# A change to a kernel

A Trainium2 kernel in raw Bass. Each change is traced through the code before it is run; then its result is given, and at the end why.

## The inputs

From the reference program:

~~~python
kernel_name = 'mk_gnn_resnorm_d4_gnn_r8_b8fc40'
~~~

The reference program's inputs, by name, type and shape:

~~~text
x: float32 [12500, 64]
src: int32 [200000]
dst: int32 [200000]
edge_attr_32: float32 [200000, 32]
edge_attr_64: float32 [200000, 64]
edge_attr_64_n2: float32 [200000, 64]
edge_attr_64_n3: float32 [200000, 64]
L0_gnn_Wq: float32 [64, 64]
L0_gnn_bq: float32 [64]
L0_gnn_Wk: float32 [64, 64]
L0_gnn_bk: float32 [64]
L0_gnn_Wv: float32 [64, 64]
L0_gnn_bv: float32 [64]
L0_gnn_Ws: float32 [64, 64]
L0_gnn_bs: float32 [64]
L0_gnn_Wg: float32 [192, 1]
L0_gnn_bg: float32 [1]
L0_gnn_ln_g: float32 [64]
L0_gnn_ln_b: float32 [64]
L0_gnn_prelu_a: float32 []
L1_gnn_W: float32 [64, 128]
L1_gnn_attn_l: float32 [2, 64]
L1_gnn_attn_r: float32 [2, 64]
L1_gnn_bn_gamma: float32 [64]
L1_gnn_bn_beta: float32 [64]
L2_gnn_W_msg: float32 [128, 64]
L2_gnn_W_q: float32 [128, 64]
L2_gnn_W_k: float32 [128, 64]
L2_gnn_W_out: float32 [64, 64]
L2_gnn_gamma: float32 [64]
L2_gnn_beta: float32 [64]
L3_gnn_msg_w1: float32 [2, 96, 64]
L3_gnn_msg_b1: float32 [2, 64]
L3_gnn_msg_w2: float32 [2, 64, 64]
L3_gnn_msg_b2: float32 [2, 64]
L3_gnn_upd_w1: float32 [128, 64]
L3_gnn_upd_b1: float32 [64]
L3_gnn_upd_w2: float32 [64, 64]
L3_gnn_upd_b2: float32 [64]
~~~

## The kernel

This version passes the check below. Parts that the changes do not touch are left out, as marked.

~~~python
from contextlib import ExitStack
import numpy as np
import concourse.bass as bass
from concourse import mybir
F32 = mybir.dt.float32
I32 = mybir.dt.int32
U32 = mybir.dt.uint32
ALU = mybir.AluOpType
ACT = mybir.ActivationFunctionType
AX = mybir.AxisListType
P = 128
J = 28
G = 7
QUAD = 4
FD = 64
# ... lines 16 to 27 left out
def bcast(ap, axis, n):
    a = ap.unsqueeze(axis)
    shape = list(a.shape)
    shape[axis] = n
    return a.to_broadcast(shape)
class Program:
    def __init__(self, nc, ins, out, n_nodes, ctx):
# ... lines 35 to 37 left out
        self.nodes_pp = ins["x"].shape[0] // P
        self.n_edges = P * self.edges_pp
        self.n_rows = P * self.nodes_pp
        self.chunks = self.edges_pp // J
        self.groups = self.nodes_pp // G
# ... lines 43 to 59 left out
        self.x = keep("x_now", [P, self.nodes_pp, FD])
        self.aux = keep("aux_now", [P, self.nodes_pp, FD])
        self.same = keep("same", [P, self.edges_pp])
        self.pen = keep("pen", [P, self.edges_pp])
        self.node = keep("node_number", [P, self.nodes_pp])
        self.end_index = keep("end_index", [P, self.nodes_pp + 2 * G], U32)
        self.start_ix = keep("start_ix", [P, self.nodes_pp], U32)
        self.first_src = keep("first_src", [P, 3 * J], U32)
        self.live = keep("live", [P, self.nodes_pp])
        self.real = keep("real", [P, self.nodes_pp])
        self.degree = keep("degree", [P, self.nodes_pp])
        self.x_share = keep("x_share", [P, self.nodes_pp])
        self.mean_share = keep("mean_share", [P, self.nodes_pp])
        self.bias_share = keep("bias_share", [P, self.nodes_pp])
        self.skip_gate = keep("skip_gate", [P, self.nodes_pp])
# ... lines 75 to 120 left out
def setup_phase(p, sems):
    nc, ins = p.nc, p.ins
    Q, T = p.find_rows // P, p.nodes_pp
# ... lines 124 to 236 left out
def search_phase(p, sems):
    nc, ins = p.nc, p.ins
    W, T, groups = p.find_cols, p.nodes_pp, p.groups
# ... lines 240 to 243 left out
    with ExitStack() as ctx:
# ... lines 245 to 348 left out
        def _(e):
# ... lines 350 to 360 left out
            def ends_of(g):
# ... lines 362 to 364 left out
                e.tensor_tensor(compared[:, :, :], picked[:, of, :], bcast(node_ps[:, now], 2, W), ALU.is_le)
# ... lines 366 to 368 left out
            def take(u):
# ... lines 370 to 374 left out
                biased = lambda out, k, m: e.tensor_tensor(
                    out, made[:, :, k * FD:m * FD], bcast(p.b_nodes[:, k * FD:m * FD], 1, 2 * n), ALU.add)
# ... lines 377 to 381 left out
                biased(p.aux[:, rows, :], 3, 4)
# ... lines 383 to 417 left out
            e.tensor_tensor(p.degree[:, :], ends[:, :], starts[:, :], ALU.subtract)
# ... lines 419 to 426 left out
            e.tensor_scalar(p.x_share[:, :], p.live[:, :], -1.0, 2.0, ALU.mult, ALU.add)
# ... lines 428 to 435 left out
            e.tensor_copy(att_wide[:, :, :], bcast(p.att_cols[:, 0:2], 2, P)).then_inc(to_pe, 1)
# ... lines 437 to 441 left out
            e.tensor_tensor(p.gate_b[:, :], wg[:, FD:2 * FD], wg[:, 2 * FD:3 * FD], ALU.subtract)
# ... lines 443 to 457 left out
            b2 = p.param["L3_gnn_msg_b2"]
            e.tensor_tensor(p.msg_bias[:, :], b2[:, 0:FD], b2[:, FD:], ALU.add)
            for g in range(0, T, 2 * G):
                gated = compared.rearrange("p t w -> p (t w)")[:, 0:2 * G * FD].rearrange("p (t f) -> p t f", f=FD)
                e.tensor_tensor(gated, p.aux[:, g:g + 2 * G, :], bcast(p.gate_a[:, :], 1, 2 * G), ALU.mult)
# ... lines 463 to 538 left out
class EdgePhase:
    def __init__(self, p, layer, ctx, gather_from, gather_into, parts=1, gathered=None):
# ... lines 541 to 548 left out
        self.ps = lambda n, s: ctx.enter_context(nc.psum_tensor(f"{tag}_{n}", s, F32))
# ... lines 550 to 676 left out
    def running_softmax(self, e, i, b):
# ... lines 678 to 682 left out
        e.tensor_tensor(self.weight_arg[:, :, :], score, peak[:, :, 1:], ALU.subtract)
        e.tensor_tensor(self.lag, peak[:, :, 0:J], bcast(self.pen_now, 1, h), ALU.add)
        e.drain()
        e.tensor_tensor(self.decay_arg[:, :, :], self.lag, peak[:, :, 1:], ALU.subtract).then_inc(self.to_exp, 1)
    def exponentials(self, e, i, b, decay):
        e.wait_ge(self.to_exp, at(i, 2, 1 + b))
        rows = decay.shape[2]
        e.activation(self.weight, self.weight_arg[:, :, :], ACT.Exp).then_inc(self.weighed, 1)
        e.activation(self.weights(b), self.weight_arg[:, :, :], ACT.Exp)
        for n in range(self.heads):
            last = e.activation(decay[:, n, :, 1:], bcast(self.decay_arg[:, n, :], 1, rows), ACT.Exp)
# ... lines 694 to 725 left out
class Chained:
    def __init__(self, ph, peaks_ps, turned_ps, sums_ps):
        self.ph, self.h, self.d, self.n = ph, ph.heads, ph.depth, ph.summed_rows
# ... lines 729 to 745 left out
        ph = self.ph
# ... lines 747 to 758 left out
    def vector(self, e):
        ph, p, h, n = self.ph, self.ph.p, self.h, self.n
# ... lines 761 to 767 left out
        e.tensor_copy(self.wide[:, :, :], bcast(ph.peak[1][:, :, J], 2, P))
        e.drain().then_inc(self.to_pe, 1)
        e.wait_ge(self.from_pe, 1)
        e.tensor_tensor(self.wide[:, :, :], self.peaks_ps, bcast(p.chain_pen[:, :], 1, h), ALU.add)
# ... lines 772 to 774 left out
        e.tensor_tensor(self.wide[:, :, :], self.wide[:, :, :], bcast(self.reach[:, :], 2, P), ALU.subtract)\
# ... lines 776 to 782 left out
        e.tensor_tensor(self.scale[:, 0, :], self.reach[:, :], self.top[:, :], ALU.subtract)
        e.tensor_tensor(self.scale[:, 1, :], own_peak, self.top[:, :], ALU.subtract).then_inc(self.to_exp, 1)
# ... lines 785 to 788 left out
        e.tensor_tensor(by_head(self.part[:, :]), by_head(self.sums_ps), bcast(self.scale[:, 0, :], 2, self.d + 1),
                        ALU.mult)
        e.tensor_tensor(own, own, bcast(self.scale[:, 1, :], 2, self.d + 1), ALU.mult)
# ... lines 792 to 816 left out
def edge_phase_0(p):
    nc = p.nc
    rows = 17
    with ExitStack() as ctx:
        tiles = p.qv_tiles
        ph = EdgePhase(p, 0, ctx, p.qv_table, lambda b, j: tiles[b][:, j, :], J // QUAD, p.qv_gathered)
# ... lines 823 to 827 left out
        decay = ph.ps("decay", [P, 4, 512])[:, :, 0:rows * (J + 1)].rearrange("p h (f j) -> p h f j", f=rows)
# ... lines 829 to 832 left out
        ph.split = 2 * rows
# ... lines 834 to 837 left out
        def _(e):
            e.wait_ge(p.k_first, 16)
            e.wait_ge(p.k_sent, 16 * p.nodes_pp)
# ... lines 841 to 848 left out
        def _(e):
            e.memset(k_rows[:, :, 0], 0.0)
            e.memset(mask[:, :, 0], 0.0)
            e.memset(decay[:, :, :, 0], 0.0)
            e.drain().then_inc(k_used, 1)
            ph.clear_carries(e)
            def chunks(i):
                for b in (0, 1):
# ... lines 857 to 883 left out
                    for n in range(4):
                        e.tensor_tensor(ph.values(b)[:, n, :, :], v[:, n, :, :], bcast(ph.weight[:, n, :], 1, 16),
# ... lines 886 to 888 left out
                    for n in range(4):
                        last = ph.scan_rows(e, b, rows * n, rows, decay[:, n, :, :])
# ... lines 891 to 903 left out
        def _(e):
            def turn_k(i, b, k):
# ... lines 906 to 908 left out
                e.activation(mask[:, :, 1:], bcast(same, 1, 16), ACT.Copy)
# ... lines 910 to 913 left out
            with e.Fori(0, ph.rounds - 1) as i:
                for b in (0, 1):
                    ph.exponentials(e, i, b, decay)
# ... lines 917 to 920 left out
            ph.exponentials(e, i, 0, decay)
            turn_k(i, 1, 1)
            ph.lay_out(e, i, 0)
            ph.exponentials(e, i, 1, decay)
# ... lines 925 to 927 left out
def edge_phase_1(p):
    nc = p.nc
    rows = 17
    with ExitStack() as ctx:
        g = [ctx.enter_context(nc.sbuf_tensor(f"g{b}", [P, J, FD], F32)) for b in (0, 1)]
        ph = EdgePhase(p, 1, ctx, p.x_tables[0], lambda b, j: g[b][:, j, :], J // QUAD)
# ... lines 934 to 937 left out
        decay = ph.ps("decay", [P, 2, 512])[:, :, 0:rows * (J + 1)].rearrange("p h (f j) -> p h f j", f=rows)
# ... lines 939 to 945 left out
        ph.split = FD + 1 + 17
# ... lines 947 to 957 left out
        def _(e):
            ph.clear_carries(e)
            e.memset(decay[:, :, :, 0], 0.0)
# ... lines 961 to 967 left out
            with e.Fori(0, ph.rounds) as i:
                for b in (0, 1):
# ... lines 970 to 973 left out
                    e.tensor_tensor(product[:, :, :, :], bcast(g[b][:, :, :], 2, 2),
                                    bcast(attn_l, 1, J), ALU.mult)
# ... lines 976 to 988 left out
                    for n in range(2):
                        e.tensor_tensor(ph.values(b)[:, n, :, :], rows_now, bcast(ph.weight[:, n, :], 1, FD),
# ... lines 991 to 993 left out
                    for n in range(2):
                        first = n * (FD + 1)
                        last = ph.scan_rows(e, b, first, 17, decay[:, n, :, :])
                        if n == 1:
                            last.then_inc(ph.part_summed, 1)
                        for part in range(3):
                            ph.scan_rows(e, b, first + 17 + 16 * part, 16, decay[:, n, :, :])
# ... lines 1001 to 1007 left out
        def _(e):
# ... lines 1009 to 1014 left out
            with e.Fori(0, ph.rounds - 1) as i:
                for b in (0, 1):
                    ph.exponentials(e, i, b, decay)
# ... lines 1018 to 1020 left out
            ph.exponentials(e, i, 0, decay)
            lay_bond(i, 1, 1)
            ph.lay_out(e, i, 0)
            ph.exponentials(e, i, 1, decay)
            ph.lay_out_first(e)
            chained.scalar(e)
def edge_phase_2(p):
# ... lines 1028 to 1031 left out
    with ExitStack() as ctx:
        se = [ctx.enter_context(nc.sbuf_tensor(f"se{b}", [P, J, P], F32)) for b in (0, 1)]
        ph = EdgePhase(p, 2, ctx, p.x_tables[1], lambda b, j: se[b][:, j, 0:FD], quads)
# ... lines 1035 to 1043 left out
        decay = ph.in_bank(rows * (J + 1)).rearrange("p (h f j) -> p h f j", h=1, f=rows)
        qo_ps = ctx.enter_context(nc.psum_tensor("qo_ps", [P, 2, P], F32))
        ps = lambda n: ctx.enter_context(nc.psum_tensor(n, [P, QUAD, P], F32))
# ... lines 1047 to 1056 left out
        ph.split = 3 * rows
# ... lines 1058 to 1076 left out
                for j in range(QUAD):
                    e.transpose(se_ps[u][:, j, :], se[b][:, QUAD * c + j, :], p.ident[:, :])
                for s, tile in enumerate((qr, qe)):
                    for half in range(2):
                        j = QUAD * c + 2 * half
                        last = e.transpose(q_ps[u][:, 2 * s + half, :],
                                           tile[b][:, j:j + 2, :].rearrange("p a f -> p (a f)"), p.ident[:, :])
                last.then_inc(turned, 1)
                if c == quads - 1:
                    e.drain().then_inc(ph.rows_free[b], 1)
                    e.drain().then_inc(ph.attr_free[b], 1)
            def multiply(i, b, c):
                n = b * quads + c
                u = n % 2
                e.wait_ge(moved, at(i, per, n + 3))
                e.wait_ge(taken, at(i, per, n + 2))
                e.wait_ge(scored, at(i, per, n + 1))
                for j in range(QUAD):
                    e.matmul(mk_ps[u][:, j, :], se_t[u][:, j, :], p.w2_mk[:, :], start=True, stop=True)
                for half in range(2):
                    e.matmul(qo_ps[:, half, :], q_t[u][:, half, :], p.w2_qr[:, :], start=True, stop=False)
                    last = e.matmul(qo_ps[:, half, :], q_t[u][:, 2 + half, :], p.w2_qe[:, :],
                                    start=False, stop=True)
                last.then_inc(multiplied, 1)
            with e.Fori(0, ph.rounds) as i:
                for b in (0, 1):
                    ph.wait_attrs(e, i, b, 3)
                    e.wait_ge(joined, at(i, 2, b + 1))
                    turn(i, b, 0)
                    for c in range(quads):
                        if c + 1 < quads - 1:
                            turn(i, b, c + 1)
                        multiply(i, b, c)
                        if c + 1 == quads - 1:
                            turn(i, b, c + 1)
            chained.tensor(e)
        @block.scalar
        def _(e):
            e.sem_inc(moved, 2)
            e.sem_inc(taken, 2)
            def move(i, b, c):
                n = b * quads + c
                u = n % 2
                e.wait_ge(turned, at(i, per, n + 1))
                e.wait_ge(multiplied, at(i, per, n + 1))
                e.activation(se_t[u][:, :, :], se_ps[u][:, :, :], ACT.Copy)
                e.activation(q_t[u][:, :, :], q_ps[u][:, :, :], ACT.Copy).then_inc(moved, 1)
            def take(i, b, c):
                n = b * quads + c
                u = n % 2
                e.wait_ge(multiplied, at(i, per, n + 3))
                e.wait_ge(scored, at(i, per, n + 1))
                e.activation(q_now[u][:, :, :], qo_ps[:, :, :].rearrange("p a (c f) -> p (a c) f", c=2),
                             ACT.Copy)
                e.activation(msg[:, QUAD * c:QUAD * (c + 1), :], mk_ps[u][:, :, 0:FD], ACT.Copy)\
                    .then_inc(taken, 1)
            def chunk(i, b, before):
                e.wait_ge(ph.rows_free[b], at(i, 1, 1))
                ph.wait_attrs(e, i, b, 3)
                e.activation(se[b][:, :, FD:], eh[b][:, :, :], ACT.Copy).then_inc(joined, 1)
                move(i, b, 0)
                e.wait_ge(msg_free, at(i, 2, b + 1))
                for c in range(quads):
                    if c + 1 < quads - 1:
                        move(i, b, c + 1)
                    take(i, b, c)
                    if c + 1 == quads - 1:
                        move(i, b, c + 1)
                    if c == 3 and before:
                        ph.lay_out(e, *before)
                ph.exponentials(e, i, b, decay)
            chunk(0, 0, None)
            with e.Fori(0, ph.rounds - 1) as i:
                chunk(i, 1, (i, 0))
                chunk(i + 1, 0, (i, 1))
            i = ph.rounds - 1
            chunk(i, 1, (i, 0))
            ph.lay_out_first(e)
            chained.scalar(e)
        @block.vector
# ... lines 1157 to 1164 stand in the diff
                e.tensor_tensor(product[:, 0:n, :], bcast(p.param["L2_gnn_beta"][:, :], 1, n),
                                bcast(p.live[:, now], 2, FD), ALU.mult)
                e.drain()
                e.tensor_tensor(p.aux[:, now, :], p.aux[:, now, :], product[:, 0:n, :], ALU.add)
                e.drain()
            e.sem_inc(msg_free, 1)
            with e.Fori(0, ph.rounds) as i:
                for b in (0, 1):
                    for c in range(quads):
                        n = b * quads + c
                        u = n % 2
                        e.wait_ge(taken, at(i, per, n + 3))
                        now = slice(QUAD * c, QUAD * (c + 1))
                        e.tensor_tensor(product[:, now, :], mk_ps[u][:, :, FD:], q_now[u][:, :, :], ALU.mult)
                        e.scalar_tensor_tensor(msg[:, now, :], mk_ps[u][:, :, 0:FD], 0.01, msg[:, now, :],
                                               ALU.mult, ALU.max).then_inc(scored, 1)
                        e.drain()
                        e.tensor_reduce(score[:, 0, now], product[:, now, :], AX.X, ALU.add)
                    e.drain()
                    e.tensor_scalar(ph.score, score[:, :, :], 0.125, None, ALU.mult)
                    ph.carry_values(e, i, b)
                    ph.running_softmax(e, i, b)
                    ph.wait_decay(e, i, b)
                    e.tensor_tensor(ph.values(b)[:, 0, :, :], msg[:, :, :].rearrange("p j d -> p d j"),
                                    bcast(ph.weight[:, 0, :], 1, FD), ALU.mult)
                    e.drain().then_inc(msg_free, 1)
                    for part in range(5):
                        last = ph.scan_rows(e, b, rows * part, rows, decay[:, 0, :, :])
                        if part == 2:
                            last.then_inc(ph.part_summed, 1)
                    e.drain().then_inc(ph.summed, 1)
            ph.lay_out_rest(e)
            chained.vector(e)
def edge_phase_3(p):
    nc = p.nc
    quads = J // QUAD
    per = 2 * quads
    K = 97
    with ExitStack() as ctx:
        comb = [ctx.enter_context(nc.sbuf_tensor(f"comb{b}", [P, J, K], F32)) for b in (0, 1)]
        ph = EdgePhase(p, 3, ctx, p.x_tables[2], lambda b, j: comb[b][:, j, 0:FD], quads)
        ea = [ph.sb(f"ea{b}", [P, J, 32]) for b in (0, 1)]
        comb_t = [ph.sb(f"comb_t{u}", [K, QUAD, P]) for u in (0, 1)]
        mask = ph.in_bank(16 * (J + 1)).rearrange("p (f j) -> p f j", f=16)
        ps = lambda n: ctx.enter_context(nc.psum_tensor(n, [P, QUAD, P], F32))
        t_ps = [ps(f"t_ps{u}") for u in (0, 1)]
        h_ps = [ps(f"h_ps{u}") for u in (0, 1)]
        joined = ph.sem("joined")
        turned = ph.sem("turned")
        moved = ph.sem("moved")
        multiplied = ph.sem("multiplied")
        taken = ph.sem("taken")
        ph.split = 5 * 16
        chained = Chained(ph, None, None, t_ps[0].rearrange("p n f -> p (n f)"))
        block = ctx.enter_context(nc.Block(no_gpsimd_drain=True))
        @block.sync
        def _(e):
            ph.sync(e, [([t[:, :, :] for t in ea], p.ins["edge_attr_32"])])
        @block.gpsimd
        def _(e):
            ph.gpsimd(e)
            chained.gpsimd(e)
        @block.tensor
        def _(e):
            e.sem_inc(multiplied, 2)
            def turn(i, b, c):
                n = b * quads + c
                ph.wait_part(e, i, b, c)
                e.wait_ge(moved, at(i, per, n + 1))
                for j in range(QUAD):
                    last = e.transpose(t_ps[n % 2][0:K, j, :], comb[b][:, QUAD * c + j, :], p.ident[:, :])
                last.then_inc(turned, 1)
                if c == quads - 1:
                    e.drain().then_inc(ph.rows_free[b], 1)
            def multiply(i, b, c):
                n = b * quads + c
                e.wait_ge(moved, at(i, per, n + 3))
                e.wait_ge(taken, at(i, per, n + 1))
                for j in range(QUAD):
                    last = e.matmul(h_ps[n % 2][:, j, :], comb_t[n % 2][:, j, :], p.w3_hidden[:, :],
# ... lines 1245 to 1295 left out
        def _(e):
            ph.clear_carries(e)
            e.memset(mask[:, :, 0], 0.0)
            with e.Fori(0, ph.rounds) as i:
                for b in (0, 1):
                    ph.carry_values(e, i, b)
                    e.tensor_copy(mask[:, :, 1:], bcast(p.same[:, rows_of(i, b, J)], 1, 16))
# ... lines 1303 to 1311 left out
class NodePhase:
    def __init__(self, p, layer, ctx):
        nc = p.nc
        self.p, self.layer, self.groups = p, layer, p.groups
        T = p.nodes_pp
# ... lines 1317 to 1319 left out
        self.ps = lambda n, s: ctx.enter_context(nc.psum_tensor(f"{tag}_{n}", s, F32))
# ... lines 1321 to 1325 left out
        self.share = self.small(T * max(h, 1)).rearrange("p (t h) -> p t h", h=max(h, 1))
        self.mean, self.inverse = self.small(T), self.small(T)
        self.finished, self.out = self.sem("finished"), self.sem("out")
    def small(self, n):
        if self.room < n:
            self.bank, self.room = self.ps(f"small{self.banks}", [P, 512]), 512
            self.banks += 1
        self.room -= n
        return self.bank[:, 512 - self.room - n:512 - self.room]
    def now(self, g):
        return slice(g * G, (g + 1) * G)
    def gather(self, e):
        for t in range(self.p.nodes_pp):
# ... lines 1339 to 1347 left out
    def shares(self, e, g, heads, depth):
# ... lines 1349 to 1352 left out
        e.tensor_tensor(share[:, now, :], share[:, now, :], bcast(self.p.live[:, now], 2, heads), ALU.mult)
        e.drain()
        return rows[:, :, :, 0:depth]
class Norm:
    def __init__(self, ph, name, square):
        self.ph, self.square = ph, square
# ... lines 1359 to 1372 left out
    def act_root(self, e, g, eps):
        var = self.ph.var[:, self.ph.now(g)]
        e.wait_ge(self.to_root, g + 1)
        e.activation(var, var, ACT.Sqrt, bias=eps, scale=1.0 / FD).then_inc(self.from_root, 1)
    def scale(self, e, g, a):
# ... lines 1378 to 1381 left out
        e.tensor_tensor(a, a, bcast(self.ph.inverse[:, now], 2, FD), ALU.mult)
# ... lines 1383 to 1397 left out
def centre(e, a, mean):
# ... lines 1399 to 1402 left out
    e.tensor_tensor(a, a, bcast(mean, 2, FD), ALU.subtract)
# ... lines 1404 to 1406 left out
        self.ph, self.wide, self.cols = ph, wide, cols
# ... lines 1408 to 1438 left out
    def __init__(self, ph, name, banks=None):
        self.ph = ph
# ... lines 1441 to 1468 left out
def node_phase_0(p):
    nc = p.nc
    T, groups = p.nodes_pp, p.groups
    with ExitStack() as ctx:
        ph = NodePhase(p, 0, ctx)
        share, inverse_gate = ph.share, ph.small(T)
        gate_b, ln_g, ln_b = ph.small(FD), ph.small(FD), ph.small(FD)
# ... lines 1476 to 1518 left out
        def _(e):
            eps = p.eps[:, 0:1]
            def sigmoid(g):
                a = gate[:, ph.now(g)]
                e.wait_ge(to_exp, g + 1)
                e.activation(a, a, ACT.Exp, bias=p.gate_bias[:, 0:1], scale=-1.0).then_inc(from_exp, 1)
# ... lines 1525 to 1536 left out
        def _(e):
# ... lines 1538 to 1540 left out
            def aggregate(g):
# ... lines 1542 to 1545 left out
                e.tensor_tensor(a.rearrange("p t (h d) -> p t h d", h=4), values,
                                bcast(share[:, now, :], 3, 16), ALU.mult)
                e.drain()
                e.tensor_tensor(d, a, bcast(gate_b, 1, G), ALU.mult)
# ... lines 1550 to 1553 left out
                e.tensor_tensor(d, p.aux[:, now, :], a, ALU.subtract)
            def mix(g):
# ... lines 1556 to 1562 left out
                e.tensor_tensor(d, d, bcast(inverse_gate[:, now], 2, FD), ALU.mult)
# ... lines 1564 to 1567 left out
            def activate(g):
# ... lines 1569 to 1571 left out
                e.tensor_tensor(a, a, bcast(ln_g, 1, G), ALU.mult)
                e.drain()
                e.tensor_tensor(a, a, bcast(ln_b, 1, G), ALU.add)
# ... lines 1575 to 1593 left out
def node_phase_1(p):
    nc = p.nc
    T, groups = p.nodes_pp, p.groups
# ... lines 1597 to 1599 left out
    with ExitStack() as ctx:
        ph = NodePhase(p, 1, ctx)
# ... lines 1602 to 1658 left out
        def _(e):
# ... lines 1660 to 1668 left out
            def light(g):
                h = held[:, g, :, :]
                e.activation(h, h, ACT.Relu, bias=bn[:, 1:2], scale=bn[:, 0:1]).then_inc(lit, 1)
            in_turn(groups, (2, move), (4, keep), per=2)
            e.wait_ge(to_root, 1)
            e.activation(bn[:, 0:1], bn[:, 2:3], ACT.Sqrt, bias=p.eps[:, 0:1], scale=1.0).then_inc(from_root, 1)
# ... lines 1675 to 1680 left out
        def _(e):
# ... lines 1682 to 1687 left out
            for s, part, sign in zip(halves, (even, odd), (1.0, -1.0)):
                e.memset(centred[s, s], -1.0 / FD)
                own = bcast(p.ident[s, s], 1, 2)
# ... lines 1691 to 1695 left out
            def aggregate(g):
# ... lines 1697 to 1699 left out
                e.tensor_tensor(agg[g % ring].rearrange("p t (h d) -> p t h d", h=2), values,
                                bcast(share[:, ph.now(g), :], 3, FD), ALU.mult)
# ... lines 1702 to 1733 left out
            e.tensor_tensor(bn[:, 1:2], p.bn_affine[:, 1:2], bn[:, 1:2], ALU.subtract)
# ... lines 1735 to 1748 left out
def node_phase_2(p):
    nc = p.nc
    T, groups = p.nodes_pp, p.groups
    early = groups - 2
    with ExitStack() as ctx:
        ph = NodePhase(p, 2, ctx)
        share, gamma = ph.share, ph.small(FD)
# ... lines 1756 to 1777 left out
                    times_next.multiply(e, g, p.w3_ux)
            in_turn(groups,
                    (1, lambda g: times_w.turn(e, g, agg[:, ph.now(g), :])),
                    (3, lambda g: times_w.multiply(e, g, p.w2_out)),
                    (17, turn_next),
                    (19, multiply_next), per=3)
        @block.scalar
        def _(e):
            def take(g):
                e.activation(other[:, ph.now(g), :], times_w.result(e, g), ACT.Copy)\
                    .then_inc(times_w.used, 1)
            def finish(g):
                second.act_scale(e, g, p.x[:, ph.now(g), :]).then_inc(times_next.given, 1)
                e.sem_inc(ph.finished, 1)
            def move_next(g):
                if g < early:
                    times_next.move(e, g)
            def take_next(g):
                if g < early:
                    e.activation(p.aux[:, ph.now(g), :], times_next.result(e, g), ACT.Copy)\
                        .then_inc(times_next.used, 1)
            in_turn(groups,
                    (2, lambda g: times_w.move(e, g)),
                    (4, take),
                    (6, lambda g: first.act_square(e, g, other[:, ph.now(g), :])),
                    (8, lambda g: first.act_root(e, g, p.eps[:, 1:2])),
                    (10, lambda g: first.act_scale(e, g, other[:, ph.now(g), :]).then_inc(first.scaled, 1)),
                    (12, lambda g: second.act_square(e, g, p.x[:, ph.now(g), :])),
                    (14, lambda g: second.act_root(e, g, p.eps[:, 0:1])),
                    (16, finish),
                    (18, move_next),
                    (20, take_next), per=3)
        @block.vector
        def _(e):
            times_w.clear(e)
            times_next.clear(e)
            e.tensor_copy(gamma, p.param["L2_gnn_gamma"][:, :])
            e.drain()
            def aggregate(g):
                now = ph.now(g)
                ph.wait_gathered(e, g)
                ph.shares(e, g, 1, FD)
                e.tensor_tensor(agg[:, now, :], ph.rows[:, now, 0:FD], share[:, now, :].to_broadcast([P, G, FD]),
                                ALU.mult)
                e.drain().then_inc(times_w.given, 1)
            def add_x(g):
                now = ph.now(g)
                o = other[:, now, :]
                e.wait_ge(times_w.used, g + 1)
                e.scalar_tensor_tensor(o, o, 0.01, o, ALU.mult, ALU.max)
                e.drain()
                e.tensor_tensor(o, o, p.x[:, now, :], ALU.add)
                e.drain()
                first.centre(e, g, o)
            def affine(g):
                now = ph.now(g)
                o, x = other[:, now, :], p.x[:, now, :]
                e.wait_ge(first.scaled, g + 1)
                e.tensor_tensor(o, o, bcast(gamma, 1, G), ALU.mult)
                e.drain()
                e.tensor_tensor(x, o, p.aux[:, now, :], ALU.add)
                e.drain()
                second.centre(e, g, x)
            in_turn(groups,
                    (0, aggregate),
                    (5, add_x),
                    (7, lambda g: first.sum_squares(e, g)),
                    (9, lambda g: first.turn_over(e, g, p.live[:, ph.now(g)])),
                    (11, affine),
                    (13, lambda g: second.sum_squares(e, g)),
                    (15, lambda g: second.turn_over(e, g)), per=3)
def node_phase_3(p):
    nc = p.nc
    T, groups = p.nodes_pp, p.groups
    early = groups - 2
    with ExitStack() as ctx:
        ph = NodePhase(p, 3, ctx)
        hidden = ph.sb("hidden", [P, T, FD])
        norm = Norm(ph, "norm", ph.rows)
        times_w, times_out = Product(ph, "w", P, FD), PairProduct(ph, "out")
# ... lines 1858 to 1864 stand in the diff
        @block.sync
        def _(e):
            for g in range(groups):
                ph.store(e, g, p.out)
            e.wait_ge(ph.out, 16 * groups)
        @block.gpsimd
        def _(e):
            ph.gather(e)
            e.drain()
        @block.tensor
        def _(e):
            for k in (0, 1):
                times_next.turn(e, k, p.x[:, ph.now(early + k), :])
            e.transpose(times_w.t_ps[0:FD, 0, 0, :], p.w3_msg[:, :], p.ident[:, :])
            e.transpose(times_w.t_ps[0:FD, 0, 1, :], p.msg_bias[:, :], p.ident[:, :]).then_inc(w_turned, 1)
            for k in (0, 1):
                times_next.multiply(e, k, p.w3_ux)
            e.wait_ge(w_moved, 1)
            e.matmul(times_w.h_ps[0][:, 0, :], turned_w[:, 0, :], p.w3_um[:, :], start=True, stop=True)
            e.matmul(times_w.h_ps[0][:, 1, :], turned_w[:, 1, :], p.w3_um[:, :], start=True, stop=True)\
                .then_inc(w_done, 1)
            e.wait_ge(w_ready, 1)
            e.wait_ge(times_next.used, 2)
            in_turn(groups,
                    (1, lambda g: times_w.turn(e, g, ph.rows[:, ph.now(g), :])),
                    (3, lambda g: times_w.multiply(e, g, w_joint)),
                    (5, lambda g: times_out.turn(e, g, hidden[:, ph.now(g), :])),
                    (7, lambda g: times_out.multiply(e, g, p.w3_upd2)), per=2)
        @block.scalar
        def _(e):
            for k in (0, 1):
                times_next.move(e, k)
            for k in (0, 1):
                e.activation(p.aux[:, ph.now(early + k), :], times_next.result(e, k), ACT.Copy)\
                    .then_inc(times_next.used, 1)
            in_turn(groups,
                    (2, lambda g: times_w.move(e, g)),
                    (6, lambda g: times_out.move(e, g, ACT.Relu, bias=p.w3_ub1[:, 0:1])),
                    (9, lambda g: norm.act_square(e, g, p.x[:, ph.now(g), :])),
                    (11, lambda g: norm.act_root(e, g, p.eps[:, 0:1])), per=2)
        @block.vector
        def _(e):
            times_next.clear(e)
            e.drain().then_inc(times_next.given, 2)
            e.wait_ge(w_turned, 1)
            e.tensor_copy(turned_w[:, :, :], times_w.t_ps[0:FD, 0, 0:2, :]).then_inc(w_moved, 1)
            b2 = p.param["L3_gnn_upd_b2"]
            e.tensor_reduce(row_mean[:, 0:1], b2[:, :], AX.X, ALU.add)
            for s in (slice(0, FD), slice(FD, P)):
                e.tensor_reduce(row_mean[s, 1:2], p.w3_upd2[s, s], AX.X, ALU.add)
# ... lines 1915 to 1921 stand in the diff
            e.tensor_copy(w_joint[:, :], times_w.h_ps[0][:, 0, :])
            e.tensor_copy(bias_row[:, :], times_w.h_ps[0][:, 1, :])
            e.tensor_copy(ph.share[:, :, 0], p.mean_share[:, :])
# ... lines 1925 to 1931 stand in the diff
                e.tensor_tensor(ph.rows[:, now, :], ph.rows[:, now, :], ph.share[:, now, :].to_broadcast([P, G, P]), ALU.mult)
                e.drain().then_inc(times_w.given, 1)
                e.tensor_tensor(hidden[:, now, :], bcast(p.bias_share[:, now], 2, FD), bcast(bias, 1, G),
                                ALU.mult)
                e.drain()
                e.tensor_tensor(hidden[:, now, :], hidden[:, now, :], p.aux[:, now, :], ALU.add)
            def join(g):
                now = ph.now(g)
                h = times_w.result(e, g)
                e.drain()
                e.tensor_tensor(hidden[:, now, :], h, hidden[:, now, :], ALU.add).then_inc(times_w.used, 1)
                e.drain().then_inc(times_out.given, 1)
            def residual(g):
                x = p.x[:, ph.now(g), :]
                h = times_out.result(e, g)
                e.tensor_tensor(x, h, x, ALU.add).then_inc(times_out.used, 1)
                e.drain().then_inc(norm.to_square, 1)
            def finish(g):
                norm.scale(e, g, p.x[:, ph.now(g), :])
                e.drain().then_inc(ph.finished, 1)
            in_turn(groups,
                    (0, mean_hidden),
                    (4, join),
                    (8, residual),
                    (10, lambda g: norm.sum_squares(e, g)),
                    (12, finish), per=2)
def gnn_program(nc, ins, out, n_nodes):
    with ExitStack() as top:
        p = Program(nc, ins, out, n_nodes, top)
        with nc.reset_on_exit(), ExitStack() as sems:
            p.qv_tiles = [sems.enter_context(nc.sbuf_tensor(f"qv{b}", [P, J, 2 * FD], F32)) for b in range(3)]
            p.qv_gathered = [[sems.enter_context(nc.semaphore(f"qv_gathered{b}_{c}")) for c in range(J // QUAD)]
                             for b in range(3)]
            p.k_all = p.x
            p.firsts = sems.enter_context(nc.sbuf_tensor("k_firsts", [P, FD], F32))
            p.k_sent, p.k_first = (sems.enter_context(nc.semaphore(n)) for n in ("k_sent", "k_first"))
            p.begun = J + J // 2
            with ExitStack() as early:
                early_sb = lambda n, s, d=F32: early.enter_context(nc.sbuf_tensor(n, s, d))
                p.zeros = early_sb("zeros", [P, J * FD])
                p.dst_i = early_sb("dst_i", [P, p.edges_pp], I32)
                p.node_i = early_sb("node_i", [P, p.nodes_pp], I32)
                p.lim_i = early_sb("lim_i", [P, 1], I32)
                p.before = early_sb("before", [P, P])
                p.att_cols = early_sb("att_cols", [FD, 4])
                p.b_nodes = early_sb("b_nodes", [P, 4 * FD])
                p.row = early_sb("found_row", [P, p.nodes_pp])
                p.row_u = early_sb("found_row_u", [P, p.nodes_pp], U32)
                early_sem = lambda n: sems.enter_context(nc.semaphore(n))
                p.dst_in, p.x_in = early_sem("dst_in"), early_sem("x_in")
                p.b_in = early_sem("b_in")
                p.loaded, p.loads = early_sem("weights_loaded"), 0
                p.k_cleared = early_sem("k_cleared")
                p.late, p.lates = early_sem("late_weights"), 0
                setup_phase(p, sems)
                search_phase(p, sems)
            edge_phase_0(p)
        with nc.reset_on_exit():
            node_phase_0(p)
            edge_phase_1(p)
            node_phase_1(p)
        with nc.reset_on_exit():
            edge_phase_2(p)
            node_phase_2(p)
        with nc.reset_on_exit():
            edge_phase_3(p)
            node_phase_3(p)
def laid_out(inputs, edges_pp, nodes_pp, find):
    n_nodes, n_edges = inputs["x"].shape[0], inputs["src"].shape[0]
    arrays = {}
    for name, a in inputs.items():
        a = np.ascontiguousarray(a)
        if name == "x":
            full = np.zeros((P * nodes_pp, a.shape[1]), a.dtype)
            full[:n_nodes] = a
        elif name in ("src", "dst") or name.startswith("edge_attr"):
            full = np.full((P * edges_pp, *a.shape[1:]), n_nodes if name == "dst" else 0, a.dtype)
            full[:n_edges] = a
            if name == "dst":
                arrays["dst_table"] = full.reshape(find)
# ... lines 2012 to 2017 left out
def kernel(**inputs):
# ... lines 2019 to 2022 left out
    nodes_pp = -(-(n_nodes + 1) // (P * 2 * G)) * 2 * G
    arrays = laid_out(inputs, edges_pp, nodes_pp, (P * HEADS, edges_pp // HEADS))
# ... lines 2025 to 2027 left out
    out = nc.dram_tensor("out_x", (P * nodes_pp, FD), F32, kind="ExternalOutput").ap()
# ... lines 2029 to 2031 left out
~~~

## The check

Each version is built for the chip and then run in the instruction-level simulator with its race detector on. The run must end, and the outputs must be finite and agree with the reference within bounds. A version can fail by a data race, a semaphore race, a deadlock, NaN or inf, wrong values, a read of memory that it has not written, or a refusal by the build. The simulator fills memory that was never written with NaN and refuses most reads of bytes that still belong to an earlier tile.

## Change 1, to the kernel above

~~~diff
--- before.py
+++ after.py
@@ -1157,8 +1157,12 @@
         def _(e):
             e.sem_inc(scored, 2)
             ph.clear_carries(e)
+            x_share = decay[:, 0, :, :].rearrange("p f j -> p (f j)")[:, 0:p.nodes_pp]
+            e.tensor_copy(x_share, p.x_share[:, :])
+            e.drain()
+            e.tensor_tensor(p.aux[:, :, :], p.x[:, :, :], bcast(x_share, 2, FD), ALU.mult)
+            e.drain()
             e.memset(decay[:, :, :, 0], 0.0)
-            e.tensor_tensor(p.aux[:, :, :], p.x[:, :, :], bcast(p.x_share[:, :], 2, FD), ALU.mult)
             for first in range(0, p.nodes_pp, J):
                 now = slice(first, min(first + J, p.nodes_pp))
                 n = now.stop - now.start
@@ -1858,7 +1862,7 @@
         times_next = PairProduct(ph, "next", (times_out.t_ps, times_out.h_ps))
         turned_w = ph.sb("turned_w", [FD, 2, P])
         w_joint = ph.sb("w_joint", [P, FD])
-        bias = ph.small(FD)
+        bias, out_bias = ph.small(FD), ph.small(FD)
         row_mean, bias_row = ph.sb("row_mean", [P, 2]), ph.sb("bias_row", [P, FD])
         w_turned, w_moved, w_done, w_ready = (ph.sem(n) for n in ("pre_turned", "pre_moved", "pre_done", "pre_ready"))
         block = ctx.enter_context(nc.Block(no_gpsimd_drain=True))
@@ -1915,7 +1919,7 @@
             e.drain()
             e.tensor_scalar(row_mean[:, :], row_mean[:, :], 1.0 / FD, None, ALU.mult)
             e.drain()
-            e.tensor_scalar(b2[:, :], b2[:, :], row_mean[:, 0:1], None, ALU.subtract)
+            e.tensor_scalar(out_bias, b2[:, :], row_mean[:, 0:1], None, ALU.subtract)
             for s in (slice(0, FD), slice(FD, P)):
                 e.tensor_scalar(p.w3_upd2[s, s], p.w3_upd2[s, s], row_mean[s, 1:2], None, ALU.subtract)
             e.wait_ge(w_done, 1)
@@ -1925,7 +1929,7 @@
             e.drain()
             e.tensor_copy(bias, bias_row[:, :])
             e.drain().then_inc(w_ready, 1)
-            e.tensor_tensor(p.x[:, :, :], p.x[:, :, :], bcast(b2[:, :], 1, T), ALU.add)
+            e.tensor_tensor(p.x[:, :, :], p.x[:, :, :], bcast(out_bias, 1, T), ALU.add)
             def mean_hidden(g):
                 now = ph.now(g)
                 ph.wait_gathered(e, g)
~~~

### Trace

1. The diff, hunk by hunk.
   - Hunk 1 (`edge_phase_2`, vector): adds a view `x_share` over `decay` in PSUM, a copy of `p.x_share` into it, a drain, the `p.aux` product reading the view, and another drain. `e.memset(decay[:, :, :, 0], 0.0)` now follows these.
   - Hunk 2 (`node_phase_3`): a second `ph.small(FD)`, named `out_bias`, 64 fp32 columns of PSUM.
   - Hunk 3: the centred `b2` goes to `out_bias` instead of back into `b2`.
   - Hunk 4: the add into `p.x` reads `out_bias`.
   - No semaphore is touched.

2. Shape of the view. `decay` is `in_bank(rows * (J + 1))`, viewed as h=1, f=rows, j=29. The scans take `rows * part` for five parts. The line for `rows` is left out. `values` for one head of FD=64 plus a weight row gives 65 rows, so rows=13 and the view has 13*29 = 377 columns. Index 0 removes h; f has step 29 and j step 1, so `p (f j)` merges into one run. Does `[:, 0:p.nodes_pp]` fit? Node phase 0 takes `small(T * 4)` from a 512-column bank, and `small` slices `512 - room - n`, so T must be at most 128. 128 < 377, so the slice is whole.

3. Operand rules. `tensor_copy` writes fp32 from SBUF to PSUM, a 4-byte write. The product has `p.x` in SBUF and the broadcast view in PSUM, output in SBUF. The Trainium skill's PSUM page allows a VectorE instruction one tensor input from PSUM; there is one here. The broadcast has step 0 only in its last dimension, giving [P, T, 64], as `p.x`. Legal.

4. Data flow on the vector queue. The copy writes columns 0..T-1 and `e.drain()` stands before the product reads them, so the read-after-write is covered. The product is followed by a drain before the memset writes column 0 of each row, which overlaps the view at 0, 29, 58 and so on. The write-after-read is covered too. The memset next meets the product of `L2_gnn_beta` and `p.live`, which touches no `decay` byte, then `e.drain()`. `p.aux` is complete before the loop adds to it.

5. Do leftover shares reach a scan? For b=0, `exponentials` writes `decay[:, n, :, 1:]` on every row, columns 1..28; the memset has zeroed column 0. Together they cover all 29 columns. The scan comes after `ph.wait_decay(e, i, b)`. In the middle and last rounds column 0 is still zero, since nothing printed writes it again. No share survives.

6. Can another engine be in that bank during the copy and the product? ScalarE's first write to `decay` is in `exponentials`, behind `e.wait_ge(self.to_exp, at(i, 2, 1 + b))`. That increment comes from `running_softmax`, after the whole preamble. Before it, `chunk(0, 0, None)` has no `lay_out`, and `move` and `take` use `se_ps`, `q_ps`, `qo_ps` and `mk_ps`. TensorE writes those same tensors, not `decay`. What else `in_bank` places in the bank is left out; the weight write also sits behind `to_exp`. The longer access to this bank is still before that signal. `clear_carries` runs on the same queue; its body is left out, but it preceded the `decay` memset without a printed overlap.

7. Deadlock through delay? `e.sem_inc(scored, 2)` is still first and `e.sem_inc(msg_free, 1)` still follows the preamble. ScalarE waits on `msg_free` only for the preamble, and no new instruction waits on ScalarE. It closes.

8. Space for `out_bias`. Layer 3 takes share, mean and inverse, 3T if its head count is at most one (`ph.share[:, :, 0]` and the broadcast to P agree), then `bias` 64 and `out_bias` 64. With T a multiple of 14 and at most 126 by step 2, this is 378+128 = 506 of 512. It stays in the first bank, provided no left-out `small` call adds to it. The slice is disjoint from `bias`, because `room` shrinks at each call.

9. Values in node phase 3. `row_mean` is reduced, drained, scaled, drained; then `out_bias = b2 - row_mean[:, 0:1]` over [P, 64], the value formerly kept in `b2`. The printed reads of `b2` are the reduction and this subtraction, both wanting the original. The consumer runs after `e.drain()`, the copy to `bias`, and `e.drain().then_inc(w_ready, 1)`. So `out_bias` has landed. The add again has a single PSUM input.

10. Bank sharing there. ScalarE and TensorE printed lines use `times_*` banks, `p.x`, `p.aux` and `norm`. `act_root` uses `ph.var`, whose allocation is left out, but it waits on `to_root`, far after this add, which runs before `in_turn`. TensorE's reads of `p.x` in `times_next.turn` precede `w_turned`, which VectorE awaited before the add. No new overlap.

11. Weighing. The riskiest new access is the temporary use of `decay`; it is closed by the two drains, by the `to_exp` wait, and by the full `1:` rewrite with the zeroed column. The remaining doubt lies in unseen `in_bank` contents and PSUM room. The forecast is that the version passes.

Verdict before the run: it passes the check (chance of passing: 90 in 100).

### Result

The version passed the check. It also gave the right result on a Trainium2 chip.

## Why change 1 passed

A near version failed with a data race:

~~~text
RaceCondition: Single-core race (core 0)
READ(bc_L3_gnn_upd_b2) without proper synchronization with prior op WRITE(bc_L3_gnn_upd_b2) which is DVE instruction #6541, but this READ is only synchronized with DVE instructions through #6540.
Prior Instruction I-29531 : DVE TensorScalarPtr out=[dt.float32@bc_L3_gnn_upd_b2_set:[[64, 128], [1, 64]]] in=[dt.float32@bc_L3_gnn_upd_b2_set:[[64, 128], [1, 64]], dt.float32@node3_row_mean_set:[[2, 128], [1, 1]]] op0=AluOpType.subtract reverse0=False op1=AluOpType.bypass reverse1=False apply_transpose=False is_tensor_scalar_addr=False is_scalar_tensor_tensor=False is_tensor_tensor_scan=False negate_second_output=False 
[cut]
~~~

From that version to this one:

~~~diff
--- before.py
+++ after.py
@@ -1920,5 +1920,5 @@
             e.tensor_scalar(row_mean[:, :], row_mean[:, :], 1.0 / FD, None, ALU.mult)
             e.drain()
-            e.tensor_scalar(b2[:, :], b2[:, :], row_mean[:, 0:1], None, ALU.subtract)
+            e.tensor_scalar(out_bias, b2[:, :], row_mean[:, 0:1], None, ALU.subtract)
             for s in (slice(0, FD), slice(FD, P)):
                 e.tensor_scalar(p.w3_upd2[s, s], p.w3_upd2[s, s], row_mean[s, 1:2], None, ALU.subtract)
@@ -1927,5 +1927,4 @@
             e.tensor_copy(bias_row[:, :], times_w.h_ps[0][:, 1, :])
             e.tensor_copy(ph.share[:, :, 0], p.mean_share[:, :])
-            e.tensor_copy(out_bias, b2[:, :])
             e.drain()
             e.tensor_copy(bias, bias_row[:, :])
~~~

The easiest place to break is the path of the centred bias from `b2` to the add into `p.x`. Here `e.tensor_scalar(out_bias, b2[:, :], row_mean[:, 0:1], ...)` writes it once. It is first read by the add with `bcast(out_bias, 1, T)`, after the `e.drain()` behind the three copies and after `e.drain().then_inc(w_ready, 1)`. The subtraction's own input `row_mean` is also drained before it.

The near version subtracted into `b2` in place and then ran `e.tensor_copy(out_bias, b2[:, :])` before that first drain. The message names this pair: the write of `bc_L3_gnn_upd_b2` is DVE #6541, and the read is synchronized only through #6540. The two `w3_upd2` subtractions, `e.wait_ge(w_done, 1)` and three copies lie between, but none orders the pair for the checker. The deciding rule comes from the message: program order on one engine does not synchronize a read with an earlier write. The Trainium skill's VectorE page likewise says a same-engine read-after-write is unsafe without a semaphore, but that one intervening DVE op removes the stale read, so harm on the chip from the near version is doubtful (not run).

The starting kernel also wrote `b2` in place; both drains stood before its read.

In `edge_phase_2`, a drain follows the copy into `x_share` and another precedes the memset that overwrites part of it.

The trace in hindsight. The forecast was right. Step 9 decided it: it follows `out_bias` from the subtraction through both drains to the add, the ordering whose lack failed the near version. Step 4 does the same for the view in `decay`. One statement in step 7 is false: ScalarE does not wait on `msg_free` only for the preamble. `chunk` waits with `e.wait_ge(msg_free, at(i, 2, b + 1))` for every chunk, and VectorE raises it again after each chunk's product with the weights. The conclusion stands, since the change leaves those waits and increments as they were and no new instruction waits on ScalarE. Step 2 inferred `rows` as 13, giving 13*29 = 377 columns, from left-out lines. Steps 6, 8 and 10 rested on unseen `in_bank` contents, unseen `small` calls and the unseen allocation of `ph.var`. The sum 378+128 = 506 holds for T at most 126. The pass settles that the space sufficed and that the checker found no conflict there; the separate chip run gave the right result.

To carry over. When an in-place result on VectorE is redirected or copied to a new buffer, check that a drain or a covering semaphore wait stands between the write and VectorE's first read of each buffer, including the read made by the copy itself.
